# A change to a kernel

A Trainium2 kernel in Tile for eight cores. Each change is traced through the code before it is run; then its result is given, and at the end why.

## The reference

~~~python
import numpy as np
import jax
import jax.numpy as jnp
def _softmax(x, axis=-1):
    return jax.nn.softmax(x, axis=axis)
def _gelu(x):
    return jax.nn.gelu(x, approximate=True)
def _silu(x):
    return jax.nn.silu(x)
def _sigmoid(x):
    return jax.nn.sigmoid(x)
def _layernorm(x, axis=-1, eps=1e-05):
    m = jnp.mean(x, axis=axis, keepdims=True)
    v = jnp.var(x, axis=axis, keepdims=True)
    return (x - m) / jnp.sqrt(v + eps)
def _scatter_add(tgt, idx, src, axis=0):
    return tgt.at[idx].add(src)
def _segment_sum(src, seg, n):
    return jax.ops.segment_sum(src, seg, n)
kernel_name = 'mk_rec_standalone_d1_rec_r8_2b2dd8'
def setup_float32(seed: int=0):
    np.random.seed(seed)
    _w = jnp.asarray
    def _rec_inputs():
        import jax
        import jax.numpy as jnp
        _rk = jax.random.key(0)
        r_features = jax.random.uniform(jax.random.fold_in(_rk, 1), (1024, 2, 5128), jnp.float32, 0.0, 1)
        r_stm = 0.00782532 + 1.00527 * jax.random.normal(jax.random.fold_in(_rk, 2), (1024, 2, 1), jnp.float32)
        return (r_features, r_stm)
    r_features, r_stm = _rec_inputs()
    def _L0_rec_setup():
        import jax, jax.numpy as jnp
        import numpy as np
        B, P, NUM_FEATURES, M = (512, 2, 5128, 512)
        key = jax.random.key(0)
        ks = jax.random.split(key, 8)
        return {'features': jax.random.uniform(ks[0], (B, P, NUM_FEATURES), dtype=jnp.float32), 'stm': jax.random.normal(ks[1], (B, P, 1), dtype=jnp.float32), 'W_ft': jax.random.normal(ks[2], (M, NUM_FEATURES), dtype=jnp.float32) * 0.01, 'b_ft': jax.random.normal(ks[3], (M,), dtype=jnp.float32) * 0.01, 'W1': jax.random.normal(ks[4], (32, 2 * M), dtype=jnp.float32) * 0.05, 'b1': jax.random.normal(ks[5], (32,), dtype=jnp.float32) * 0.05, 'W2': jax.random.normal(ks[6], (1, 32), dtype=jnp.float32) * 0.1, 'b2': jax.random.normal(ks[7], (1,), dtype=jnp.float32) * 0.1}
    _L0_rec_all = _L0_rec_setup()
    _L0_rec_in = {k: v for k, v in _L0_rec_all.items() if k in ('W_ft', 'b_ft', 'W1', 'b1', 'W2', 'b2')}
    del _L0_rec_all
    return {'r_features': r_features, 'r_stm': r_stm, 'L0_rec_W_ft': _L0_rec_in['W_ft'], 'L0_rec_b_ft': _L0_rec_in['b_ft'], 'L0_rec_W1': _L0_rec_in['W1'], 'L0_rec_b1': _L0_rec_in['b1'], 'L0_rec_W2': _L0_rec_in['W2'], 'L0_rec_b2': _L0_rec_in['b2']}
def reference_float32(r_features, r_stm, L0_rec_W_ft, L0_rec_b_ft, L0_rec_W1, L0_rec_b1, L0_rec_W2, L0_rec_b2):
    import jax
    import jax.numpy as jnp
    def _L0_rec_ref(features, stm, W_ft, b_ft, W1, b1, W2, b2):
        import jax, jax.numpy as jnp
        import numpy as np
        B, P, NUM_FEATURES, M = (512, 2, 5128, 512)
        w = jnp.einsum('bpf,mf->bpm', features, W_ft) + b_ft
        accumulator = stm * w
        l1_x = jnp.clip(accumulator, 0.0, 1.0).reshape(features.shape[0], -1)
        l2_x = jnp.clip(l1_x @ W1.T + b1, 0.0, 1.0)
        return l2_x @ W2.T + b2
    y = _L0_rec_ref(r_features, r_stm, L0_rec_W_ft, L0_rec_b_ft, L0_rec_W1, L0_rec_b1, L0_rec_W2, L0_rec_b2)
    return y
_drawn_inputs = setup_float32
def setup_float32(seed=0):
    import zlib
    import numpy as np
    out = dict(_drawn_inputs(seed))
    spreads = {}
    factors = {'L0_rec_b_ft': 2.797}
    for name, (base, spread) in spreads.items():
        noise = np.random.default_rng([zlib.crc32(name.encode()), seed]).standard_normal(out[name].shape)
        drawn = base * np.exp(spread * noise) if base else spread * noise
        out[name] = jnp.asarray(drawn.astype(out[name].dtype))
    for name, factor in factors.items():
        out[name] = (out[name] * factor).astype(out[name].dtype)
    return out
def setup_inputs():
    return {k: jnp.asarray(v).astype(jnp.bfloat16) for k, v in setup_float32(0).items()}
def reference(**inputs):
    out = reference_float32(**{k: v.astype(jnp.float32) for k, v in inputs.items()})
    return jax.tree.map(lambda v: v.astype(jnp.bfloat16), out)
~~~

## The kernel

This version passes the check below.

~~~python
from concourse import bass, mybir
from concourse.replica_groups import get_hbm_peer
ALU = mybir.AluOpType
AF = mybir.ActivationFunctionType
BF = mybir.dt.bfloat16
F32 = mybir.dt.float32
ET = mybir.EngineType
HALF = 256
K = 2564
KS = 256
KREM = 4
BLK = 64
KQ = (K - KS - KREM) // 4
CHUNKS = (4, 5)
WPARTS = ((0, 1), (1, 1), (2, 2)), ((0, 2), (2, 2))
def input_shard_spec():
    pair = ("core_a", "core_b")
    return {"r_features": (pair, None, "hbm"), "r_stm": (pair, None, None), "L0_rec_W_ft": (None, "hbm")}
def kernel(tc, ins, outs):
    nc = tc.nc
    F = ins["r_features"][:, :, :].rearrange("b p k -> (b p) k")
    W = ins["L0_rec_W_ft"]
    Wg = W[:, :].rearrange("(g r) k -> r g k", r=32)
    W1 = ins["L0_rec_W1"]
    with tc.sbuf_pool(name="sb", bufs=1) as sb, tc.psum_pool(name="ps", bufs=1) as ps:
        accs = [ps.tile([128, 2, HALF], F32, name=f"accs{h}") for h in range(2)]
        acck = [ps.tile([128, HALF], F32, name=f"acck{m}") for m in range(4)]
        tps = [ps.tile([128, HALF], F32, name=f"tps{i}") for i in range(2)]
        last_k = [acck[3][:, 0:128], tps[1][:, 0:128]]
        warm = sb.tile([128, 512], BF, name="warm")
        ident = sb.tile([128, 128], BF, name="ident")
        wn = sb.tile([128, 4, 256], BF, name="wn")
        fn = sb.tile([128, 4, 256], BF, name="fn")
        wnT = [[sb.tile([128, 256], BF, name=f"wnT{h}_{k}") for k in range(2)] for h in range(2)]
        fnT = [sb.tile([128, 2, 256], BF, name=f"fnT{k}") for k in range(2)]
        XF, XW, TF, TW = [], [], [], []
        for c, nb in enumerate(CHUNKS):
            spans = [(b, min(2, nb - b)) for b in range(0, nb, 2)]
            XF.append([sb.tile([128, 8, nb * BLK], BF, name=f"xf{c}_{h}") for h in range(2)])
            XW.append({(m, t): sb.tile([128, 4 * t, nb * BLK], BF, name=f"xw{c}_{m}") for m, t in WPARTS[c]})
            TF.append([[(b, n, sb.tile([128, n, 256, 2], BF, name=f"tf{c}_{h}_{b}")) for b, n in spans] for h in range(2)])
            TW.append([[(b, n, sb.tile([128, n, 128, 2], BF, name=f"tw{c}_{m}_{b}")) for b, n in (spans if c == 0 and m < 3 or m == 0 else [(0, nb)])] for m in range(4)])
        xr = sb.tile([32, 32, 32], BF, name="xr")
        tr0 = sb.tile([32, 1024], BF, name="tr0")
        tr = sb.tile([128, 1024], BF, name="tr")
        TS = [sb.tile([128, n, 256, 2], BF, name=f"ts{b}") for b, n, _ in TF[1][1]]
        x1 = sb.tile([128, 8, 32], BF, name="x1")
        t1 = sb.tile([128, 8, 32], BF, name="t1")
        stmb = sb.tile([128, HALF], BF, name="stmb")
        b1r = sb.tile([1, 32], BF, name="b1r")
        ones = sb.tile([1, 128], BF, name="ones")
        scr = sb.tile([1, 128], BF, name="scr")
        w2b = sb.tile([128, 33], BF, name="w2b")
        send = sb.tile([128, 4, HALF], BF, name="send")
        recvs = [sb.tile([128, HALF], BF, name=f"recvs{i}") for i in range(2)]
        recv = sb.tile([128, 4, HALF], BF, name="recv")
        z = [sb.tile([128, HALF], F32, name=f"z{m}") for m in range(4)]
        u = [send[:, 0, :]] + [sb.tile([128, HALF], BF, name=f"u{m}")[:] for m in range(1, 4)]
        l1x = [sb.tile([128, HALF], BF, name=f"l1x{m}") for m in range(4)]
        l2 = sb.tile([128, 33], BF, name="l2")
        prod = sb.tile([128, 33], BF, name="prod")
        col = sb.tile([128, 32], BF, name="col")
        mine = sb.tile([128, 32], BF, name="mine")
        every = sb.tile([4, 8, 32], BF, name="every")
        l1ps = tps[0][:, 0:32]
        order = {ET.PE, ET.DVE, ET.SP, ET.Activation}
        with (
            tc.collective(replica_groups=[list(range(8))], shared_outs=[recv[:], every[:]], sems=2) as cc,
            tc.manual_schedule(engines=order),
            nc.allow_non_contiguous_dma(reason="small parameter loads"),
        ):
            got, done = cc.sems
            nc.vector.memset(warm[:], 0.0)
            nc.gpsimd.memset(ident[:], 1.0)
            nc.gpsimd.affine_select(out=ident[:], in_=ident[:], compare_op=ALU.is_equal, fill=0.0, base=0,
                                    pattern=[[-1, 128]], channel_multiplier=1)
            nc.vector.memset(xr[:], 0.0)
            nc.vector.memset(tr[:], 0.5)
            def load_w(eng, c, part, c0, n, qs=range(4)):
                m, t = part
                for q in qs:
                    s = KS + KQ * q + c0
                    eng.dma_start(out=XW[c][part][32 * q:32 * q + 32, :, :], in_=Wg[:, 4 * m:4 * (m + t), s:s + n])
            def load_f(c, h, c0, n):
                src = F[bass.ds(offs[h], HALF), :].rearrange("(g r) k -> r g k", r=32)
                for q in range(4):
                    s = KS + KQ * q + c0
                    nc.sync.dma_start(out=XF[c][h][32 * q:32 * q + 32, :, :], in_=src[:, :, s:s + n])
            def natural(x):
                return x[:, 0:256].rearrange("(t p) k -> p t k", p=128)
            for t in range(2):
                nc.scalar.dma_start(out=fn[:, 2 * t:2 * t + 2, :], in_=natural(F[256 * t:256 * t + 256, :]))
            nc.scalar.dma_start(out=wn[:], in_=natural(W))
            vpar = nc.vector.snap(nc.vector.partition_id() % 2)
            slots = [nc.vector.snap(256 - vpar * 256), nc.vector.snap(vpar * 256)]
            n = CHUNKS[0] * BLK
            par = nc.sync.snap(nc.sync.partition_id() % 2)
            offs = [nc.sync.snap(HALF - par * HALF), nc.sync.snap(par * HALF)]
            load_w(nc.scalar, 0, (0, 1), 0, n, (2, 3))
            nc.scalar.copy(scr[:], ident[0:1, :])
            for part in WPARTS[0][:2]:
                load_w(nc.gpsimd, 0, part, 0, n, (0, 1))
            nc.gpsimd.dma_start(out=tr[:].rearrange("(q r) n -> q r n", q=4)[:, KREM, 512:1024],
                                in_=ins["L0_rec_b_ft"][:].unsqueeze(0).to_broadcast([4, 512]))
            nc.gpsimd.memset(ones[:], 1.0)
            nc.gpsimd.memset(l2[:], 1.0)
            nc.gpsimd.memset(col[:], 0.0)
            load_f(0, 0, 0, n)
            load_w(nc.sync, 0, (1, 1), 0, n, (2, 3))
            load_w(nc.sync, 0, (2, 2), 0, n)
            load_f(0, 1, 0, n)
            c0, n = n, CHUNKS[1] * BLK
            load_f(1, 0, c0, n)
            stm = ins["r_stm"][:, :, :].rearrange("b p o -> o (b p)")
            for part in WPARTS[1]:
                load_w(nc.sync, 1, part, c0, n)
                if part[0] == 0:
                    nc.sync.dma_start(out=stmb[:], in_=stm[:, bass.ds(offs[1], HALF)].to_broadcast([128, HALF]))
            load_f(1, 1, c0, n)
            nc.sync.dma_start(out=b1r[:], in_=ins["L0_rec_b1"][:].unsqueeze(0))
            nc.sync.dma_start(out=w2b[:, 0:32], in_=ins["L0_rec_W2"][:, :].to_broadcast([128, 32]))
            nc.sync.dma_start(out=w2b[:, 32:33], in_=ins["L0_rec_b2"][:].unsqueeze(1).to_broadcast([128, 1]))
            started = [set(), set()]
            def mm_s(m, lhsT, rhs):
                h = m // 2
                nc.tensor.matmul(accs[h][:, m % 2, :], lhsT=lhsT, rhs=rhs, start=not started[0] & {h}, stop=False, skip_group_check=True)
                started[0].add(h)
            def mm_k(m, lhsT, rhs, last=False):
                if m == 3:
                    for i, acc in enumerate(last_k):
                        nc.tensor.matmul(acc, lhsT=lhsT, rhs=rhs[:, 128 * i:128 * i + 128], start=m not in started[1], stop=last, skip_group_check=True)
                    started[1].add(m)
                    return
                nc.tensor.matmul(acck[m][:], lhsT=lhsT, rhs=rhs, start=m not in started[1], stop=last, skip_group_check=True)
                started[1].add(m)
            def flip_pe(banks, src, h, dsts):
                for kt in range(2):
                    off = 256 * kt if len(banks) == 1 else 0
                    out = banks[kt % len(banks)].bitcast(BF)[:, off:off + 256]
                    for t in range(2):
                        nc.tensor.transpose(out[:, 128 * t:128 * t + 128], src[:, 2 * h + t, 128 * kt:128 * kt + 128], ident[:])
                    if len(banks) == 2:
                        nc.vector.tensor_copy(dsts[kt], out)
                if len(banks) == 1:
                    for kt in range(2):
                        nc.vector.tensor_copy(dsts[kt], banks[0].bitcast(BF)[:, 256 * kt:256 * kt + 256])
            def flip_w(banks, h):
                flip_pe(banks, wn, h, [t[:] for t in wnT[h]])
            def flip_f(banks, h):
                flip_pe(banks, fn, h, [t[:].rearrange("p s r -> p (s r)")[:, bass.ds(slots[h], 256)] for t in fnT])
            def idle(n):
                for i in range(n):
                    nc.tensor.matmul(acck[3][:], lhsT=warm[:, 0:128], rhs=warm[:, 0:256], start=True, stop=True)
            def flip(dst, src, b, n):
                s = src[:, :, b * BLK:(b + n) * BLK].bitcast(F32).rearrange("p g (b r) -> p b g r", b=n)
                d = dst[:].rearrange("p b n two -> p b (n two)").bitcast(F32).rearrange("p b (g r) -> p b g r", r=32)
                nc.vector.transpose(d, s)
            def mm_nat(mm, h, m):
                for kt in range(2):
                    mm(m, wnT[m // 2][kt][:, 128 * (m % 2):128 * (m % 2) + 128], fnT[kt][:, h, :])
            def flips_w(c, m, spans=slice(None)):
                (first, t), = [p for p in WPARTS[c] if p[0] <= m < p[0] + p[1]]
                flips(TW[c][m][spans], XW[c][first, t][:, 4 * (m - first):4 * (m - first) + 4, :])
            def flips(dst, src):
                for b, n, t in dst:
                    flip(t, src, b, n)
            idle(9)
            flip_f([t[:] for t in acck[0:2]], 0)
            flip_f([t[:] for t in acck[2:4]], 1)
            flip_w([t[:] for t in tps], 0)
            flip_w([accs[1][:].rearrange("p a b -> p (a b)")], 1)
            for mm, h in ((mm_s, 0), (mm_k, 1)):
                for m in range(4):
                    mm_nat(mm, h, m)
            def block(tiles, b):
                return next(t[:, b - b0] for b0, n, t in tiles if b0 <= b < b0 + n)
            def bulk(mm, c, h, ms, end=False, scaled=False):
                for m in ms:
                    for b in range(CHUNKS[c]):
                        tf = TS[b // 2][:, b % 2] if scaled else block(TF[c][h], b)
                        tw = block(TW[c][m], b)
                        for e in range(2):
                            kw = {"last": True} if end and (b + 1, e) == (CHUNKS[c], 1) else {}
                            mm(m, tw[:, :, e], tf[:, :, e], **kw)
            def rem(mm, h, m, q):
                lo, hi = 32 * q, 32 * q + KREM + 1
                mm(m, tr[lo:hi, 512 + 128 * m:640 + 128 * m], tr[lo:hi, 256 * h:256 * h + 256])
            flips_w(0, 0)
            flips(TF[0][0], XF[0][0])
            for m in range(1, 4):
                flips_w(0, m)
            flips(TF[0][1], XF[0][1])
            nc.gpsimd.tensor_copy(xr[:, 0:32:16, 0], TW[0][1][0][2][0:32, 0, 0:2, 0])
            for src, g in ((F, 0), (W, 16)):
                nc.gpsimd.dma_start(out=xr[:, g:g + 16, 0:KREM], in_=src[:, K - KREM:K].rearrange("(g r) k -> r g k", r=32))
            for h in range(2):
                nc.vector.transpose(tr0[:, bass.ds(slots[h], 256)], xr[:, 8 * h:8 * h + 8, :].rearrange("p g k -> p (g k)"))
            nc.vector.transpose(tr0[:, 512:1024], xr[:, 16:32, :].rearrange("p g k -> p (g k)"))
            for q in range(4):
                f, w = q // 2, 2 + q % 2
                copy = nc.scalar.copy if q < 2 else nc.vector.tensor_copy
                copy(*(t.rearrange("p (b c) -> p b c", b=4)[:, f:w + 1:w - f, :] for t in (tr[32 * q:32 * q + KREM, :], tr0[0:KREM, :])))
            bulk(mm_s, 0, 0, range(4))
            bulk(mm_k, 0, 1, range(4))
            for i in range(2):
                rem(mm_s, 0, i, 0)
                rem(mm_s, 0, 2 + i, 1)
                rem(mm_k, 1, i, 2)
                rem(mm_k, 1, 2 + i, 3)
            cols = [slice(0, 128), slice(128, 256)]
            flips(TF[1][0], XF[1][0])
            nc.gpsimd.tensor_copy(x1[:, 0, 0:2], TF[1][0][0][2][:, 0, 0, :])
            for q in range(4):
                nc.gpsimd.dma_start(out=x1[32 * q:32 * q + 32, :, :], in_=W1[:, :].rearrange("j (t f) -> j t f", t=8)[:, :, 32 * q:32 * q + 32])
            for m in range(2):
                flips_w(1, m)
            nc.vector.tensor_tensor(acck[2][:], acck[2][:], stmb[:], op=ALU.mult)
            flips_w(1, 2)
            for acc, c in zip(last_k, cols):
                nc.vector.tensor_tensor(acc, acc, stmb[:, c], op=ALU.mult)
            flips_w(1, 3)
            nc.vector.transpose(t1[:].rearrange("p t j -> p (t j)"), x1[:].rearrange("p t j -> p (t j)"))
            flips(TF[1][1], XF[1][1])
            for (b, n, tf), ts in zip(TF[1][1], TS):
                eng = nc.vector if n == 2 else nc.gpsimd
                eng.tensor_tensor(ts[:], tf[:], stmb[:].unsqueeze(1).unsqueeze(3).to_broadcast([128, n, 256, 2]), op=ALU.mult)
            for h in range(2):
                bulk(mm_s, 1, 0, (2 * h, 2 * h + 1))
                nc.scalar.copy(send[:, 2 * h:2 * h + 2, :], accs[h][:, :, :])
            for arm in tc.SwitchCoreId([ET.Pool], n=128):
                peer = get_hbm_peer(arm.pa)
                cc.remote_dma(recv[:], send[:], remote_sem=got, pid=peer.peer_pid, routing_id=peer.peer_routing_id,
                              dma_engine_mask=peer.peer_dma_mask)
            def l1mm(m, last=False):
                for p in range(2):
                    nc.tensor.matmul(l1ps, lhsT=l1x[m][:].rearrange("f (b p) -> f p b", p=2)[:, p, :], rhs=t1[:, 4 * p + m, :],
                                     start=False, stop=last and p == 1)
            def clip(out, x):
                nc.vector.tensor_scalar(out, x, 0.0, 1.0, op0=ALU.max, op1=ALU.min)
            for m in range(3):
                bulk(mm_k, 1, 1, (m,), end=True, scaled=m > 1)
                if m == 0:
                    cc.wait_inc(got, 16, acquire=[recv[:]])
                    for i in (1, 0):
                        nc.gpsimd.tensor_tensor(recvs[i][:], recv[:, 2 + i, :], stmb[:], op=ALU.mult)
                    for acc, c in zip(last_k, cols):
                        nc.vector.tensor_tensor(acc, acc, recvs[1][:, c], op=ALU.add)
                if m < 2:
                    eng = nc.vector if m else nc.gpsimd
                    nc.vector.tensor_tensor(z[m][:], acck[m][:], recv[:, m, :], op=ALU.add)
                    eng.tensor_tensor(u[m], z[m][:], stmb[:], op=ALU.mult)
                    if m:
                        clip(l1x[m][:], u[m])
                else:
                    nc.vector.tensor_tensor(u[m], acck[m][:], recvs[0][:], op=ALU.add)
            for i, (acc, c) in enumerate(zip(last_k, cols)):
                for b in range(CHUNKS[1]):
                    tw = block(TW[1][3], b)
                    for e in range(2):
                        nc.tensor.matmul(acc, lhsT=tw[:, :, e], rhs=TS[b // 2][:, b % 2, c, e], start=False,
                                         stop=(b + 1, e) == (CHUNKS[1], 1), skip_group_check=True)
                clip(l1x[3][:, c], acc)
                if i == 0:
                    clip(l1x[2][:], u[2])
                    clip(l1x[0][:], u[0])
            nc.tensor.matmul(l1ps, lhsT=ones[:], rhs=b1r[:], start=True, stop=False)
            for m in range(4):
                l1mm(m, last=m == 3)
            nc.vector.tensor_scalar(l2[:, 0:32], l1ps, 0.0, 1.0, op0=ALU.max, op1=ALU.min)
            nc.vector.scalar_tensor_tensor(prod[:], l2[:], 1.0, w2b[:], op0=ALU.mult, op1=ALU.mult, accum_out=col[:, 0:1])
            nc.vector.transpose(mine[:], col[:])
            rows = mine[:].rearrange("(q r) f -> q r f", r=32)[:, 0]
            cc.remote_dma_broadcast_einops(every[:], rows, remote_sem=done, repeat="R p f -> S p R f")
            cc.wait_inc(done, 16, acquire=[every[:]])
        nc.sync.dma_start(out=outs[0][:, :].flatten().rearrange("(r q f) -> q r f", r=8, q=4), in_=every[:])
~~~

## The check

Each version is built for the chip and then run in the instruction-level simulator with its race detector on. The run must end, and the outputs must be finite and agree with the reference within bounds. A version can fail by a data race, a semaphore race, a deadlock, NaN or inf, wrong values, a read of memory that it has not written, or a refusal by the build. The simulator fills memory that was never written with NaN and refuses most reads of bytes that still belong to an earlier tile. Tile gives a tile its slot at its first write; tiles of one tag take their slots in the order in which the code first writes them, while other ready work may be reordered; a deadlock over slots is found when the kernel is built.

## Change 1, to the kernel above

~~~diff
--- before.py
+++ after.py
@@ -10,7 +10,8 @@
 KS = 256
 KREM = 4
 BLK = 64
-KQ = (K - KS - KREM) // 4
+KN = KS + KREM
+KQ = (K - KN) // 4
 CHUNKS = (4, 5)
 WPARTS = ((0, 1), (1, 1), (2, 2)), ((0, 2), (2, 2))
 def input_shard_spec():
@@ -29,8 +30,10 @@
         last_k = [acck[3][:, 0:128], tps[1][:, 0:128]]
         warm = sb.tile([128, 512], BF, name="warm")
         ident = sb.tile([128, 128], BF, name="ident")
-        wn = sb.tile([128, 4, 256], BF, name="wn")
-        fn = sb.tile([128, 4, 256], BF, name="fn")
+        wn = sb.tile([128, 4, KN + 1], BF, name="wn")
+        fn = sb.tile([128, 4, KN], BF, name="fn")
+        wnr = sb.tile([128, 4, 4, 32], BF, name="wnr")
+        fnr = sb.tile([128, 4, 4, 32], BF, name="fnr")
         wnT = [[sb.tile([128, 256], BF, name=f"wnT{h}_{k}") for k in range(2)] for h in range(2)]
         fnT = [sb.tile([128, 2, 256], BF, name=f"fnT{k}") for k in range(2)]
         XF, XW, TF, TW = [], [], [], []
@@ -40,8 +43,6 @@
             XW.append({(m, t): sb.tile([128, 4 * t, nb * BLK], BF, name=f"xw{c}_{m}") for m, t in WPARTS[c]})
             TF.append([[(b, n, sb.tile([128, n, 256, 2], BF, name=f"tf{c}_{h}_{b}")) for b, n in spans] for h in range(2)])
             TW.append([[(b, n, sb.tile([128, n, 128, 2], BF, name=f"tw{c}_{m}_{b}")) for b, n in (spans if c == 0 and m < 3 or m == 0 else [(0, nb)])] for m in range(4)])
-        xr = sb.tile([32, 32, 32], BF, name="xr")
-        tr0 = sb.tile([32, 1024], BF, name="tr0")
         tr = sb.tile([128, 1024], BF, name="tr")
         TS = [sb.tile([128, n, 256, 2], BF, name=f"ts{b}") for b, n, _ in TF[1][1]]
         x1 = sb.tile([128, 8, 32], BF, name="x1")
@@ -74,23 +75,23 @@
             nc.gpsimd.memset(ident[:], 1.0)
             nc.gpsimd.affine_select(out=ident[:], in_=ident[:], compare_op=ALU.is_equal, fill=0.0, base=0,
                                     pattern=[[-1, 128]], channel_multiplier=1)
-            nc.vector.memset(xr[:], 0.0)
-            nc.vector.memset(tr[:], 0.5)
+            nc.vector.memset(fnr[:], 0.5)
+            nc.vector.memset(wnr[:], 0.0)
             def load_w(eng, c, part, c0, n, qs=range(4)):
                 m, t = part
                 for q in qs:
-                    s = KS + KQ * q + c0
+                    s = KN + KQ * q + c0
                     eng.dma_start(out=XW[c][part][32 * q:32 * q + 32, :, :], in_=Wg[:, 4 * m:4 * (m + t), s:s + n])
             def load_f(c, h, c0, n):
                 src = F[bass.ds(offs[h], HALF), :].rearrange("(g r) k -> r g k", r=32)
                 for q in range(4):
-                    s = KS + KQ * q + c0
+                    s = KN + KQ * q + c0
                     nc.sync.dma_start(out=XF[c][h][32 * q:32 * q + 32, :, :], in_=src[:, :, s:s + n])
             def natural(x):
-                return x[:, 0:256].rearrange("(t p) k -> p t k", p=128)
+                return x[:, 0:KN].rearrange("(t p) k -> p t k", p=128)
             for t in range(2):
-                nc.scalar.dma_start(out=fn[:, 2 * t:2 * t + 2, :], in_=natural(F[256 * t:256 * t + 256, :]))
-            nc.scalar.dma_start(out=wn[:], in_=natural(W))
+                nc.scalar.dma_start(out=fn[:, 2 * t:2 * t + 2, 0:KN], in_=natural(F[256 * t:256 * t + 256, :]))
+            nc.scalar.dma_start(out=wn[:, :, 0:KN], in_=natural(W))
             vpar = nc.vector.snap(nc.vector.partition_id() % 2)
             slots = [nc.vector.snap(256 - vpar * 256), nc.vector.snap(vpar * 256)]
             n = CHUNKS[0] * BLK
@@ -98,10 +99,13 @@
             offs = [nc.sync.snap(HALF - par * HALF), nc.sync.snap(par * HALF)]
             load_w(nc.scalar, 0, (0, 1), 0, n, (2, 3))
             nc.scalar.copy(scr[:], ident[0:1, :])
+            apar = nc.scalar.snap(nc.scalar.partition_id() % 2)
+            aslots = [nc.scalar.snap(256 - apar * 256), nc.scalar.snap(apar * 256)]
             for part in WPARTS[0][:2]:
                 load_w(nc.gpsimd, 0, part, 0, n, (0, 1))
-            nc.gpsimd.dma_start(out=tr[:].rearrange("(q r) n -> q r n", q=4)[:, KREM, 512:1024],
-                                in_=ins["L0_rec_b_ft"][:].unsqueeze(0).to_broadcast([4, 512]))
+                if part[0] == 0:
+                    nc.gpsimd.dma_start(out=wn[:, :, KN:KN + 1],
+                                        in_=ins["L0_rec_b_ft"][:].rearrange("(t p o) -> p t o", p=128, o=1))
             nc.gpsimd.memset(ones[:], 1.0)
             nc.gpsimd.memset(l2[:], 1.0)
             nc.gpsimd.memset(col[:], 0.0)
@@ -148,6 +152,11 @@
                 flip_pe(banks, wn, h, [t[:] for t in wnT[h]])
             def flip_f(banks, h):
                 flip_pe(banks, fn, h, [t[:].rearrange("p s r -> p (s r)")[:, bass.ds(slots[h], 256)] for t in fnT])
+            def flip_rem(bank, src, t):
+                nc.tensor.transpose(bank.bitcast(BF)[:, 128 * t:128 * t + 128],
+                                    src[:, t].rearrange("p q k -> p (q k)"), ident[:])
+            def spread(copy, dst, src, t, n, k):
+                copy(dst[:, t:t + n, :, 0:k], src[:, t:t + n, KS:KS + k].unsqueeze(2).to_broadcast([128, n, 4, k]))
             def idle(n):
                 for i in range(n):
                     nc.tensor.matmul(acck[3][:], lhsT=warm[:, 0:128], rhs=warm[:, 0:256], start=True, stop=True)
@@ -165,18 +174,29 @@
                 for b, n, t in dst:
                     flip(t, src, b, n)
             idle(9)
+            spread(nc.vector.tensor_copy, fnr, fn, 0, 2, KREM)
             flip_f([t[:] for t in acck[0:2]], 0)
+            spread(nc.vector.tensor_copy, fnr, fn, 2, 2, KREM)
             flip_f([t[:] for t in acck[2:4]], 1)
+            for t in range(4):
+                flip_rem(accs[0][:].rearrange("p a b -> p (a b)"), fnr, t)
+            for h in range(2):
+                nc.scalar.copy(tr[:, bass.ds(aslots[h], 256)],
+                               accs[0][:].rearrange("p a b -> p (a b)").bitcast(BF)[:, 256 * h:256 * h + 256])
             flip_w([t[:] for t in tps], 0)
             flip_w([accs[1][:].rearrange("p a b -> p (a b)")], 1)
-            for mm, h in ((mm_s, 0), (mm_k, 1)):
+            spread(nc.scalar.copy, wnr, wn, 0, 4, KREM + 1)
+            for mm, h in ((mm_k, 1), (mm_s, 0)):
                 for m in range(4):
                     mm_nat(mm, h, m)
+            for t in range(4):
+                flip_rem(tps[0][:], wnr, t)
+            nc.scalar.copy(tr[:, 512:1024], tps[0][:].bitcast(BF))
             def block(tiles, b):
                 return next(t[:, b - b0] for b0, n, t in tiles if b0 <= b < b0 + n)
-            def bulk(mm, c, h, ms, end=False, scaled=False):
+            def bulk(mm, c, h, ms, end=False, scaled=False, blocks=None):
                 for m in ms:
-                    for b in range(CHUNKS[c]):
+                    for b in blocks or range(CHUNKS[c]):
                         tf = TS[b // 2][:, b % 2] if scaled else block(TF[c][h], b)
                         tw = block(TW[c][m], b)
                         for e in range(2):
@@ -190,23 +210,15 @@
             for m in range(1, 4):
                 flips_w(0, m)
             flips(TF[0][1], XF[0][1])
-            nc.gpsimd.tensor_copy(xr[:, 0:32:16, 0], TW[0][1][0][2][0:32, 0, 0:2, 0])
-            for src, g in ((F, 0), (W, 16)):
-                nc.gpsimd.dma_start(out=xr[:, g:g + 16, 0:KREM], in_=src[:, K - KREM:K].rearrange("(g r) k -> r g k", r=32))
-            for h in range(2):
-                nc.vector.transpose(tr0[:, bass.ds(slots[h], 256)], xr[:, 8 * h:8 * h + 8, :].rearrange("p g k -> p (g k)"))
-            nc.vector.transpose(tr0[:, 512:1024], xr[:, 16:32, :].rearrange("p g k -> p (g k)"))
-            for q in range(4):
-                f, w = q // 2, 2 + q % 2
-                copy = nc.scalar.copy if q < 2 else nc.vector.tensor_copy
-                copy(*(t.rearrange("p (b c) -> p b c", b=4)[:, f:w + 1:w - f, :] for t in (tr[32 * q:32 * q + KREM, :], tr0[0:KREM, :])))
-            bulk(mm_s, 0, 0, range(4))
-            bulk(mm_k, 0, 1, range(4))
+            bulk(mm_s, 0, 0, range(1), blocks=range(2))
             for i in range(2):
                 rem(mm_s, 0, i, 0)
                 rem(mm_s, 0, 2 + i, 1)
                 rem(mm_k, 1, i, 2)
                 rem(mm_k, 1, 2 + i, 3)
+            bulk(mm_s, 0, 0, range(1), blocks=range(2, 4))
+            bulk(mm_s, 0, 0, range(1, 4))
+            bulk(mm_k, 0, 1, range(4))
             cols = [slice(0, 128), slice(128, 256)]
             flips(TF[1][0], XF[1][0])
             nc.gpsimd.tensor_copy(x1[:, 0, 0:2], TF[1][0][0][2][:, 0, 0, :])
~~~

### Trace

1. The diff, hunk by hunk.
 - Constants: `KN = KS + KREM` = 260, `KQ = (K - KN) // 4`.
 - Tiles: `wn` becomes [128,4,261], `fn` [128,4,260]; `fnr` and `wnr` [128,4,4,32] are added; `xr` and `tr0` go.
 - Memsets: `fnr` 0.5 and `wnr` 0.0 on DVE; the memset of `tr` goes.
 - `load_w`, `load_f`, `natural`: base column 260, natural width 260.
 - ACT gains `apar` and `aslots`; the bias DMA now lands in `wn[:, :, 260:261]`.
 - New helpers `flip_rem` and `spread`; `flip_rem` uses `accs[0]` and `tps[0]` as scratch; ACT fills `tr`.
 - The natural matmuls run `mm_k` before `mm_s`; `bulk` takes `blocks`; the `xr`/`tr0` path is removed; `rem` moves after the first two blocks of m = 0.

2. Is K covered exactly once? `KQ` = (2564 − 260)/4 = 576, as before. Quarter q starts at 260 + 576q. Chunk 0 takes 256 columns and chunk 1 takes 320, together 576. The last column is 260 + 1728 + 576 = 2564. The natural part takes 0..255 and the remainder 256..259. No gap or overlap exists.

3. Are `fn` and `wn` fully written before they are read? `fn[:, 2 * t:2 * t + 2, 0:KN]` for t = 0 and 1 fills all four slices. `wn[:, :, 0:KN]` comes from the ACT queue and column 260 from Pool. The bias view `"(t p o) -> p t o"` puts element 128t + p at partition p, slice t, which is the row order of `natural(W)`. The two DMAs write disjoint bytes. The ACT spread reads `wn[..., 256:261]`, so Tile makes it depend on both.

4. Does the odd row length of `wn` break an operand? Slice t starts at 522t bytes, a multiple of 2. The Trainium skill's SBUF page asks only for a start at a multiple of the element size, which is 2 for bf16. The PE reads and the ACT read of `wn` meet that.

5. `spread` for `fn`: the destination `fnr[:, 0:2, :, 0:4]` is [128,2,4,4]; the source [128,2,4], unsqueezed and broadcast, is the same shape with a zero step. For `wn` it is [128,4,4,5]. Each has three free dimensions, a count that `flip` already uses on DVE. `fnr` is otherwise 0.5, `wnr` otherwise 0, both from the memsets, so every byte that the transposes read is written.

6. What does `flip_rem` leave in `tr`? `src[:, t]` flattens to 128 columns with index 32q + k, so after the transpose partition 32q + k holds remainder column k, replicated for each q. `rem` reads partitions 32q..32q+4: four remainder rows and row 4. On the F side row 4 is the untouched 0.5; on the W side it is the bias. Half the bias per core, with the pair's partials added, gives it once. This agrees with the old 0.5 scheme.

7. Column placement: t = 0..3 write bf16 columns 0, 128, 256 and 384 of the scratch bank, 1024 bytes, inside the 2048 bytes of `accs[0]`. ACT copies 256h..256h+255 to `aslots[h]`. For parity 0, h = 0 goes to 256 and h = 1 to 0; for parity 1 they go to 0 and 256. That is the rule of `slots` in `flip_f` and of `offs` in `load_f`. Both copies together cover columns 0..511 on either parity. `tps[0]` is [128,256] fp32, 512 bf16 columns, and fills 512..1023 at 128t, which is where `rem` reads 128m. No part of `tr` stays unwritten, so the removed memset leaves no NaN.

8. Does scratch use disturb a sum in PSUM? Two `accs` of 2 KiB, four `acck` and two `tps` fill eight banks, one tile each. Transposes clear has_written bits over their bank, by the Trainium skill's PSUM page, so the order matters. In `accs[0]` the four transposes precede the first `mm_s`, whose `start` is True for h = 0; m = 1 then finds clear bits in its columns and overwrites. In `tps[0]` the transposes fall after `mm_k` has opened `tps[1][:, 0:128]`, but that is another bank. `tps[0]` holds no sum until `l1ps` starts with `start=True`.

9. Are the bank accesses ordered? On `accs[0]`: PE transposes, ACT copies, PE `mm_s`. On `tps[0]`: PE transposes, DVE copies to `wnT[0]`, PE `flip_rem`, ACT copy, and much later `l1ps`. Each pair touches the same tile, so Tile's RAW and WAR tracking places the wait. Reading bf16 from PSUM is legal for ScalarE and the destinations are in SBUF.

10. Can the fixed orders deadlock? DVE: memsets, spread 0, `flip_f` 0 copies, spread 1, `flip_f` 1 copies, `flip_w` copies. PE: idle, `flip_f` 0, `flip_f` 1, `flip_rem` F, `flip_w`, `mm_k`, `mm_s`, `flip_rem` W. ACT: DMAs, the `scr` copy, snaps, two `tr` copies, spread W, last `tr` copy. `flip_rem` F needs only the spreads, which need only `fn` DMAs and memsets. ACT's `tr` copies need `flip_rem` F. `mm_s` needs those copies; `flip_rem` W needs spread W, which needs the Pool bias DMA and the DVE memset. Pool's DMA depends on nothing later. Every edge points backward.

11. Reordered natural matmuls: `mm_k` needs `acck` free, and the `flip_f` copies that read it come earlier on DVE. m = 3 writes `acck[3]` and `tps[1]`, both drained by DVE copies before. `started[1]` still gives True on each first trip.

12. `bulk` with blocks: m = 0 runs b = 0, 1, then remainders, then b = 2, 3, then m = 1..3. Every block is summed once. `blocks or range(...)` gets non-empty ranges. `end` is False in these calls, so `last` does not fire early. The eight `rem` calls cover m = 0..3 for both halves once, with the same q as before.

13. Removed waits: the old Pool copy into `xr` read `TW[0][1]` only to hold back the remainder DMAs; with `xr` gone nothing consumes it. No other line names `xr` or `tr0`. Space: 4096 bytes per partition go, 2048 come with `fnr` and `wnr`, and `wn` and `fn` grow by 72.

14. Weighing: the riskiest new access is the scratch use of `accs[0]` and `tps[0]` beside open sums. It is closed by the position of `flip_rem` before the first `mm_s`, whose `start` is True, and by `tps[1]` being a separate bank. The remaining doubt is a builder check on the ACT write at a register offset or on the one-element bias DMA; the latter stands under `allow_non_contiguous_dma`. The forecast is a pass.

Verdict before the run: it passes the check (chance of passing: 88 in 100).

### Result

The version passed the check.

## Why change 1 passed

A near version gave wrong values:

~~~text
AssertionError: relative error 7.380401e-02 > 2e-2
assert 0.07380400787176329 < 0.02
~~~

From that version to this one:

~~~diff
--- before.py
+++ after.py
@@ -76,5 +76,5 @@
             nc.gpsimd.affine_select(out=ident[:], in_=ident[:], compare_op=ALU.is_equal, fill=0.0, base=0,
                                     pattern=[[-1, 128]], channel_multiplier=1)
-            nc.vector.memset(fnr[:], 1.0)
+            nc.vector.memset(fnr[:], 0.5)
             nc.vector.memset(wnr[:], 0.0)
             def load_w(eng, c, part, c0, n, qs=range(4)):
~~~

The near version breaks at the bias row. `spread(nc.scalar.copy, wnr, wn, 0, 4, KREM + 1)` puts `L0_rec_b_ft` in slot 4 of each 32-wide group of `wnr`. On the feature side `spread` copies only `KREM` columns, so slot 4 of `fnr` keeps its memset value. After the transposes that value stands in row `32 * q + 4` of `tr`, and `rem`, which reads `lo` to `lo + KREM + 1`, multiplies it by the bias.

Each core of a pair holds half of the 5128 feature columns and runs `rem` for both the half it sends and the half it keeps. The received partial is then added, as in `nc.vector.tensor_tensor(z[m][:], acck[m][:], recv[:, m, :], op=ALU.add)`. The bias therefore enters every output twice, and `nc.vector.memset(fnr[:], 0.5)` makes the two shares add up to one.

The near version differs only in that line, with 1.0. It adds the bias twice in full, stays finite, and gives the message's relative error of 0.0738 against a bound of 2e-2. The rule comes from the code: the weights of a term that both partials carry must sum to one, here half in each.

The scratch banks are safe because `flip_rem` on `accs[0]` is issued before the first `mm_s`, whose `start` is True, and `tps[0]` holds no open sum then.

The trace in hindsight. Step 6 decided it: row 4 is "the untouched 0.5" and the pair's partials restore the bias once, which is just what the near version's run shows.

Step 10 is false in "needs only the spreads": `flip_rem` also reads `ident[:]`, written by the Pool memset and `affine_select`. That work waits on nothing later, so no cycle follows. Step 2 is off by one in "The last column is": 2564 is the exclusive end and the last column is 2563; the coverage it claims still holds.

The result settles the two doubts left in step 14: the build accepted the ACT write at a register offset and the one-element bias DMA. Steps 8 and 9, on scratch use of `accs[0]` and `tps[0]`, agree with the pass; their behaviour on a chip is not run.

To carry over. When a bias is folded into a matmul as an extra row and the contraction is split over two cores whose partials are added, follow the constant row from its memset to the final add and check that the shares sum to one.
